# Extra clock-keeping filler matmuls in the tail steps of the TensorE attention pipeline

A Trainium2 kernel in raw Bass, reviewed for correctness before it was run.

## The reference

~~~python
import numpy as np
import jax
import jax.numpy as jnp
def _softmax(x, axis=-1):
    return jax.nn.softmax(x, axis=axis)
def _gelu(x):
    return jax.nn.gelu(x, approximate=True)
def _silu(x):
    return jax.nn.silu(x)
def _sigmoid(x):
    return jax.nn.sigmoid(x)
def _layernorm(x, axis=-1, eps=1e-05):
    m = jnp.mean(x, axis=axis, keepdims=True)
    v = jnp.var(x, axis=axis, keepdims=True)
    return (x - m) / jnp.sqrt(v + eps)
def _scatter_add(tgt, idx, src, axis=0):
    return tgt.at[idx].add(src)
def _segment_sum(src, seg, n):
    return jax.ops.segment_sum(src, seg, n)
kernel_name = 'mk_metaformer_d1_conv_nchw512_r4_29a44b'
def setup_inputs(seed: int=0):
    np.random.seed(seed)
    _w = jnp.asarray
    def _rec_inputs():
        import jax
        import jax.numpy as jnp
        _gk = jax.random.key(seed)
        x = -0.0003482 + 1 * jax.random.normal(jax.random.fold_in(_gk, 1), (4, 128, 24, 24), jnp.float32)
        return x
    x = _rec_inputs()
    def _L0_conv_setup():
        import jax, jax.numpy as jnp
        import numpy as np
        HEADS = 8
        DIM = 128
        SCALE = (DIM // HEADS) ** (-0.5)
        key = jax.random.key(seed)
        k1, k2, k3, k4 = jax.random.split(key, 4)
        B, C, H, W = (4, DIM, 24, 24)
        x = jax.random.normal(k1, (B, C, H, W), dtype=jnp.float32)
        w_qkv = jax.random.normal(k2, (3 * DIM, DIM), dtype=jnp.float32) * DIM ** (-0.5)
        w_out = jax.random.normal(k3, (DIM, DIM), dtype=jnp.float32) * DIM ** (-0.5)
        b_out = jax.random.normal(k4, (DIM,), dtype=jnp.float32) * 0.01
        return {'x': x, 'w_qkv': w_qkv, 'w_out': w_out, 'b_out': b_out}
    _L0_conv_all = _L0_conv_setup()
    _L0_conv_in = {k: v for k, v in _L0_conv_all.items() if k in ('w_qkv', 'w_out', 'b_out')}
    del _L0_conv_all
    def _L0_ffn_setup():
        import jax, jax.numpy as jnp
        import numpy as np
        K = 2
        key = jax.random.key(seed)
        k1, k2, k3, k4 = jax.random.split(key, 4)
        B, L, D, H, E = (8, 256, 128, 256, 16)
        x = jax.random.normal(k1, (B, L, D), dtype=jnp.float32)
        W_gate = jax.random.normal(k2, (D, E), dtype=jnp.float32) * 0.02
        W1 = jax.random.normal(k3, (E, D, H), dtype=jnp.float32) * 0.02
        W2 = jax.random.normal(k4, (E, H, D), dtype=jnp.float32) * 0.02
        return {'x': x, 'W_gate': W_gate, 'W1': W1, 'W2': W2}
    _L0_ffn_all = _L0_ffn_setup()
    _L0_ffn_in = {k: v for k, v in _L0_ffn_all.items() if k in ('W_gate', 'W1', 'W2')}
    del _L0_ffn_all
    return {'x': x, 'L0_conv_w_qkv': _L0_conv_in['w_qkv'], 'L0_conv_w_out': _L0_conv_in['w_out'], 'L0_conv_b_out': _L0_conv_in['b_out'], 'L0_ffn_W_gate': _L0_ffn_in['W_gate'], 'L0_ffn_W1': _L0_ffn_in['W1'], 'L0_ffn_W2': _L0_ffn_in['W2']}
def reference(x, L0_conv_w_qkv, L0_conv_w_out, L0_conv_b_out, L0_ffn_W_gate, L0_ffn_W1, L0_ffn_W2):
    import jax
    import jax.numpy as jnp
    def _L0_conv_ref(x, w_qkv, w_out, b_out):
        import jax, jax.numpy as jnp
        import numpy as np
        HEADS = 8
        DIM = 128
        SCALE = (DIM // HEADS) ** (-0.5)
        b, c, h, w = x.shape
        heads = HEADS
        d = c // heads
        qkv = jnp.einsum('bchw,oc->bohw', x, w_qkv)
        qkv = qkv.reshape(b, 3, heads, d, h, w)
        qkv = jnp.transpose(qkv, (1, 0, 2, 4, 5, 3))
        q, k, v = (qkv[0], qkv[1], qkv[2])
        dots = jnp.einsum('bhxid,bhxjd->bhxij', q, k) * SCALE
        attn = jax.nn.softmax(dots, axis=-1)
        out = jnp.einsum('bhxij,bhxjd->bhxid', attn, v)
        out = jnp.transpose(out, (0, 1, 4, 2, 3)).reshape(b, heads * d, h, w)
        out = jnp.einsum('bchw,oc->bohw', out, w_out) + b_out[None, :, None, None]
        return out
    def _L0_ffn_ref(x, W_gate, W1, W2):
        import jax, jax.numpy as jnp
        import numpy as np
        K = 2
        B, L, D = x.shape
        E = W_gate.shape[1]
        xf = x.reshape(-1, D)
        T = xf.shape[0]
        probs = jax.nn.softmax(xf @ W_gate, axis=-1)
        top_g, top_i = jax.lax.top_k(probs, K)
        gates = jnp.zeros((T, E), dtype=x.dtype).at[jnp.arange(T)[:, None], top_i].set(top_g)
        def step(y, params):
            W1e, W2e, ge = params
            h = jax.nn.gelu(xf @ W1e, approximate=False)
            return (y + ge[:, None] * (h @ W2e), None)
        y0 = jnp.zeros((T, D), dtype=x.dtype)
        y, _ = jax.lax.scan(step, y0, (W1, W2, gates.T))
        return y.reshape(B, L, D)
    def _gn(v, G=32, eps=1e-05):
        B_, C_, H_, W_ = v.shape
        g = v.reshape(B_, G, C_ // G, H_, W_)
        m = jnp.mean(g, axis=(2, 3, 4), keepdims=True)
        s = jnp.var(g, axis=(2, 3, 4), keepdims=True)
        return ((g - m) / jnp.sqrt(s + eps)).reshape(v.shape)
    def _ln_c(v, eps=1e-06):
        m = jnp.mean(v, axis=1, keepdims=True)
        s = jnp.var(v, axis=1, keepdims=True)
        return (v - m) / jnp.sqrt(s + eps)
    def _ln_t(v, eps=1e-05):
        m = jnp.mean(v, axis=-1, keepdims=True)
        s = jnp.var(v, axis=-1, keepdims=True)
        return (v - m) / jnp.sqrt(s + eps)
    def _to_tokens(v):
        B_, C_, H_, W_ = v.shape
        return v.reshape(B_, C_, H_ * W_).transpose(0, 2, 1)
    def _from_tokens(t, like):
        B_, C_, H_, W_ = like.shape
        return t.transpose(0, 2, 1).reshape(B_, C_, H_, W_)
    x = x + _L0_conv_ref(_ln_c(x), L0_conv_w_qkv, L0_conv_w_out, L0_conv_b_out)
    t = _to_tokens(x)
    t = t + _L0_ffn_ref(_ln_t(t), L0_ffn_W_gate, L0_ffn_W1, L0_ffn_W2)
    x = _from_tokens(t, x)
    return x
_drawn_inputs = setup_inputs
def setup_inputs(seed=0):
    import zlib
    import numpy as np
    out = dict(_drawn_inputs(seed))
    spreads = {}
    factors = {'L0_conv_b_out': 5.786, 'L0_ffn_W_gate': 8.0, 'L0_ffn_W1': 8.0, 'L0_ffn_W2': 8.0}
    for name, (base, spread) in spreads.items():
        noise = np.random.default_rng([zlib.crc32(name.encode()), seed]).standard_normal(out[name].shape)
        drawn = base * np.exp(spread * noise) if base else spread * noise
        out[name] = jnp.asarray(drawn.astype(out[name].dtype))
    for name, factor in factors.items():
        out[name] = (out[name] * factor).astype(out[name].dtype)
    return out
~~~

## The kernel before

This version passed the check below.

Parts that the change does not touch are left out, as marked.

~~~python
from contextlib import ExitStack
import numpy as np
import concourse.bass as bass
from concourse import mybir
F32 = mybir.dt.float32
BF16 = mybir.dt.bfloat16
I32 = mybir.dt.int32
U32 = mybir.dt.uint32
ALU = mybir.AluOpType
ACT = mybir.ActivationFunctionType
AX = mybir.AxisListType
P = 128
B, C, H, W = 4, 128, 24, 24
HEADS = 8
HD = C // HEADS
SCALE = HD ** -0.5
E = 16
HID = 256
NHALF = HID // P
EPS_C = 1e-6
EPS_T = 1e-5
TOK = B * H * W
RG = 4
WP = 32
GT = RG * W
NG = 3
CT = NG * GT
CR = NG * RG
NCH = TOK // CT
HF = 2
HQ = HEADS // HF
NP = HEADS // 2
TOPK = 2
TS = 128
CAP = TOK + TS
RW = C + 4
ID, GATE = C, C + 1
NT = (TOPK * TOK + E * (TS - 1)) // TS + 1
XB = 8
WB = 4
HEAD = NT % XB
LOOPS = NT // XB - 1
YROWS = TOPK * TOK
WARM = 10
KEEP = 2
IN_RANGE = "clamped where the tile table is worked out"
SKIP = 8192
def build(nc, x, w_qkv, w_out, b_out, w_gate, w1, w2, out):
    x_v = x.rearrange("b c h w -> c b (h w)")
    out_v = out.rearrange("b c h w -> c b (h w)")
    slots = nc.dram_tensor("slots", (E * CAP, RW), F32, kind="Internal").ap()
    y_rows = nc.dram_tensor("y_rows", (YROWS, C), F32, kind="Internal").ap()
    ctx = ExitStack()
    with ctx:
        def sb(name, shape, dt=F32):
            return ctx.enter_context(nc.sbuf_tensor(name, shape, dt))
        def sem(name):
            return ctx.enter_context(nc.semaphore(name))
# ... lines 59 to 153 left out
        NY = TOK // P
        FB = 4
        YB = [(m, min(m + FB, NY)) for m in range(0, NY, FB)]
# ... lines 157 to 159 left out
        ps = ctx.enter_context(nc.psum_tensor("ps", [P, 8 * 512], F32))
# ... lines 161 to 163 left out
        TL = ps[0:GT, TR_B * 512:TR_B * 512 + NG * (C + E)]
        POS = ps[0:GT, POS_B * 512:POS_B * 512 + NG * E]
        CNT = ps[0:P, POS_B * 512 + 64:POS_B * 512 + 64 + E]
        TAB = ps[0:P, POS_B * 512 + 128:POS_B * 512 + 128 + 3 * NT]
# ... lines 168 to 239 left out
        NCST = 12
        CREDIT = 1
        TPI = 2
# ... lines 243 to 317 left out
        def _(pool):
# ... lines 319 to 325 left out
            pool.wait_ge(s_cst, 3)
            g.affine_select(out=ident[:, :], in_=ident[:, :], compare_op=ALU.not_equal, fill=1.0,
                            base=0, pattern=[[-1, P]], channel_multiplier=1).then_inc(s_cst, 1)
            g.affine_select(out=tri[:, :], in_=tri[:, :], compare_op=ALU.is_ge, fill=1.0,
                            base=0, pattern=[[-1, GT]], channel_multiplier=1).then_inc(s_cst, 1)
            g.affine_select(out=hmask[:, :], in_=hmask[:, :], compare_op=ALU.is_ge, fill=0.0,
                            base=0, pattern=[[-HD, HEADS]], channel_multiplier=1).then_inc(s_cst, 1)
            pool.wait_ge(s_cst, 6)
            g.affine_select(out=hmask[:, :], in_=hmask[:, :], compare_op=ALU.is_ge, fill=0.0,
                            base=HD - 1, pattern=[[HD, HEADS]], channel_multiplier=-1).then_inc(s_cst, 1)
            exact = dict(allow_small_or_imprecise_dtypes=True)
# ... lines 337 to 483 left out
        def _(dve):
# ... lines 485 to 520 left out
            NS = HF * NG * HQ
# ... lines 522 to 646 left out
                if has(n - 1):
                    slot_rows(n - 1, o)
            dve.wait_ge(s_win, 64)
            steps(dve, step)
            step_no = [0]
            def then(*steps_of_one_level):
                for ins in steps_of_one_level:
                    ins.then_inc(s_v, 1)
                    step_no[0] += 1
                dve.wait_ge(s_v, step_no[0])
            dve.wait_ge(s_cnt, 1)
            then(v.tensor_copy(cnt[:, :], CNT),
                 v.tensor_scalar(nt_i[:, :], CNT, float(TS - 1), None, ALU.add))
            then(v.tensor_scalar(nt_i[:, :], nt_i[:, :], TS.bit_length() - 1, None, ALU.logical_shift_right))
            then(v.tensor_copy(nt_f[:, :], nt_i[:, :]))
            then(v.tensor_tensor_scan(ct_f[:, :], one_e[:, :], nt_f[:, :], 0.0, ALU.mult, ALU.add))
            past = facts[:, 0, 1:]
            then(v.tensor_scalar(past, ct_f[:, :], iota_p[:, 0:1], None, ALU.is_le))
            then(v.tensor_tensor(facts[:, 1, 1:], past, nt_f[:, :], ALU.mult),
                 v.tensor_tensor(mine[:, 1:], past[:, 0:E - 1], past[:, 1:], ALU.subtract),
                 v.tensor_scalar(mine[:, 0:1], past[:, 0:1], -1.0, 1.0, ALU.mult, ALU.add))
            then(v.tensor_tensor(facts[:, 2, 1:], mine[:, :], cnt[:, :], ALU.mult))
            then(v.tensor_reduce(sums3[:, :], facts[:, :, :], AX.X, ALU.add))
            expert, first, count = (sums3[:, k:k + 1] for k in range(3))
            then(v.scalar_tensor_tensor(list_row[:, :], first, -float(TS), iota_s[:, :], ALU.mult, ALU.add),
                 v.tensor_scalar(e_c[:, :], expert, float(E - 1), None, ALU.min),
                 v.tensor_scalar(none[:, :], expert, float(E), float(TS), ALU.is_equal, ALU.mult))
            then(v.scalar_tensor_tensor(start[:, :], count, -float(TS), list_row[:, :], ALU.add, ALU.min))
            then(v.tensor_scalar(start[:, :], start[:, :], 0.0, None, ALU.max))
            v.scalar_tensor_tensor(vals[:, 0:1], e_c[:, :], float(CAP), start[:, :], ALU.mult, ALU.add)
            v.tensor_scalar(vals[:, 1:2], e_c[:, :], float(HID + NHALF * C), None, ALU.mult)
            v.tensor_scalar(vals[:, 2:3], list_row[:, :], start[:, 0:1], none[:, 0:1], ALU.subtract,
                            ALU.add).then_inc(s_facts, 1)
            dve.wait_ge(s_tabp, 1)
            v.tensor_copy(offs_i[:, :, :].rearrange("p a t -> p (a t)"), TAB[:, 0:2 * NT]).then_inc(s_tab, 1)
            v.tensor_scalar(skip[:, :], TAB[:, 2 * NT:], iota_p[:, 0:1], float(SKIP), ALU.is_gt,
                            ALU.mult).then_inc(s_tab, 1)
            dve.wait_ge(s_tab, 2)
            def ahead(off, i, j):
                b = j % XB
                dve.wait_ge(s_ld[b], used(i, j))
                if j >= XB:
                    dve.wait_ge(s_ysc[b], used(i, j - XB))
                elif not isinstance(i, int):
                    dve.wait_ge(s_ysc[b], i * 16)
                v.tensor_copy(gate[b][:, :], xs[b][:, GATE:GATE + 1])
                v.tensor_tensor(ret[b][:, :], xs[b][:, ID:ID + 1].bitcast(U32), skip[:, bass.ds(i * XB + j, 1)],
                                ALU.add).then_inc(s_ret, 1)
                v.tensor_copy(we[j % WB][:, :], w_flat[:, bass.ds(off, HID + NHALF * C)]).then_inc(s_we, 1)
            def expert_offsets(t, n):
                return nc.values_load_multi_w_load_instructions(
                    woff[0:1, bass.ds(t, n)], engines=(dve.engine,), min_val=0,
                    max_val=(E - 1) * (HID + NHALF * C), skip_runtime_bounds_check_because=IN_RANGE)[1]
            def gated(i, j):
                dve.wait_ge(s_yp, i * XB + j + 1)
                v.tensor_scalar(y_sb[j % XB][:, :], bank(6 + j % 2, C), gate[j % XB][:, :], None,
                                ALU.mult).then_inc(s_y, 1)
            def run(i, j0, offs):
                for j, off in enumerate(offs):
                    gated(i, j0 + j - 1)
                    ahead(off, i, j0 + j + 2)
            dve.wait_ge(s_wl, 16 * (1 + NHALF))
            w_flat = w_sb[:, :, :].rearrange("p e n -> p (e n)")
            offs = expert_offsets(0, HEAD + 2)
            for j in range(3):
                ahead(offs[j], 0, j)
            run(0, 1, offs[3:])
            with dve.Fori(0, LOOPS) as i:
                run(i, HEAD, expert_offsets(i * XB + HEAD + 2, XB))
            run(0, HEAD + LOOPS * XB, expert_offsets(HEAD + LOOPS * XB + 2, XB - 2))
            for t in range(NT - 3, NT):
                gated(0, t)
            def both(b, n0, n1):
                dve.wait_ge(s_yk[b], 16 * TOPK)
                v.tensor_tensor(ysum[:, n0 * C:n1 * C], yk[:, 0, n0 * C:n1 * C], yk[:, 1, n0 * C:n1 * C],
                                ALU.add).then_inc(s_ys, 1)
            def last_sum(b, n0, n1):
                dve.wait_ge(s_yt, b + 1)
                v.tensor_tensor(fin[:, n0 * P:n1 * P], ps[:, n0 * P:n1 * P], t_sb[:, n0 * P:n1 * P],
                                ALU.add).then_inc(s_fin, 1)
            both(0, *YB[0])
            for b in range(len(YB)):
                if b + 1 < len(YB):
                    both(b + 1, *YB[b + 1])
                last_sum(b, *YB[b])
        @block.tensor
        def _(pe):
            mm = nc.tensor.matmul
            pe.wait_ge(s_cstv, 1)
            for _ in range(WARM):
                mm(bank(7), zeros[:, 0:P], zeros[:, :], start=True, stop=True)
            pe.wait_ge(s_cst, NCST)
            pe.wait_ge(s_win, 64)
            for k in range(3):
                nc.tensor.transpose(ps[:, 512 + k * C:512 + (k + 1) * C], wqkv_sb[:, k, :], ident[:, :])
            nc.tensor.transpose(ps[:, 512 + 3 * C:512 + 4 * C], wout_sb[:, :], ident[:, :]).then_inc(s_wtp, 1)
            pe.wait_ge(s_cstv, 2)
            mm(bank(0, E), cmat[:, :], wg[:, :], start=True, stop=True).then_inc(s_wtp, 1)
            pe.wait_ge(s_wt, 2)
            pe.wait_ge(s_xin[0], 16)
            def centre(k):
                if isinstance(k, int) and k == 2:
                    pe.wait_ge(s_xin[1], 16)
                if not isinstance(k, int) or k > 0:
                    pe.wait_ge(s_q, k)
                mm(bank(XC_Q, CT), cmat[:, :], x_sb[:, bass.ds(k * CT, CT)], start=True,
                   stop=True).then_inc(s_xc, 1)
            def variance(k, c):
                pe.wait_ge(s_sq, k + 1)
                if not isinstance(k, int) or k > 0:
                    pe.wait_ge(s_km, k)
                mm(bank(VAR_K, CT), avg[:, :], sq[c][:, :], start=True, stop=True).then_inc(s_var, 1)
            def query_proj(k, c):
                pe.wait_ge(s_xn, k + 1)
                mm(bank(XC_Q, CT), wT[:, 0, :], xn[c][:, :].rearrange("p (a w) -> p a w", w=WP)[:, :, 0:W],
                   start=True, stop=True).then_inc(s_qp, 1)
            def key_proj(k, c):
                mm(bank(VAR_K, CT), wT[:, 1, :], xn[c][:, :].rearrange("p (a w) -> p a w", w=WP)[:, :, 0:W],
                   start=True, stop=True).then_inc(s_kp, 1)
            def value_rows(k, c):
                if isinstance(k, int) and k == 1:
                    pe.wait_ge(s_vs, 1)
                elif not isinstance(k, int) or k > 1:
                    pe.wait_ge(s_o, k - 1)
                for gr in range(NG):
                    last = mm(ps[:, V_B * 512 + gr * C:V_B * 512 + (gr + 1) * C], xn[c][:, gr * P:(gr + 1) * P],
                              wT[:, 2, :], start=True, stop=True)
                last.then_inc(s_vp, 1)
            def fill(n, k):
                for _ in range(k if isinstance(n, int) and not has(n + 3) else 0):
                    mm(ps[:, POS_B * 512 + 256:(POS_B + 1) * 512], zeros[:, 0:P], zeros[:, 0:256], start=True, stop=True)
            def keep_clock(k):
                pe.wait_ge(s_sub, k + 1)
                for _ in range(KEEP):
                    mm(bank(S0), zeros[:, 0:P], zeros[:, :], start=True, stop=True)
            def scores(k, c, gr):
                if gr == 0:
                    if not isinstance(k, int) or k > 0:
                        pe.wait_ge(s_sub, k)
                    pe.wait_ge(s_q, k + 1)
                    pe.wait_ge(s_km, k + 1)
                    pe.sem_inc(s_carrier, 1)
                for r in range(RG):
                    row = gr * RG + r
                    for f in range(HF):
                        col = (S0 + f) * 512 + gr * HQ * W
                        last = mm(ps[r * 32:(r + 1) * 32, col:col + HQ * W],
                                  qs[c][f * 64:(f + 1) * 64, row * WP:(row + 1) * WP],
                                  km[c][f * 64:(f + 1) * 64, :, row * W:(row + 1) * W],
                                  start=True, stop=True)
                if gr == NG - 1:
                    last.then_inc(s_s, 1)
            def attend_ready(n):
                pe.wait_ge(s_vs, n + 2 if has(n + 1) else n + 1)
                if not isinstance(n, int) or n > 0:
                    pe.wait_ge(s_tl, n)
                    pe.wait_ge(s_pb, n - 1 + CREDIT)
                pe.wait_ge(s_et, n + 1)
                pe.sem_inc(s_carrier, 1)
            def attend(n, c, gr):
                for p in range(NP):
                    for r in range(RG):
                        a0 = (2 * p // HQ) * NG * HQ + gr * HQ + 2 * p % HQ
                        out_ap = av_view[p * 32:(p + 1) * 32, r, :, gr * W:(gr + 1) * W]
                        last = mm(out_ap, vs[c][r * 32:(r + 1) * 32, gr * C + p * 32:gr * C + (p + 1) * 32],
                                  exT[c][r * 32:(r + 1) * 32, a0:a0 + 2, 0:W], start=True, stop=True)
                if gr == NG - 1:
                    last.then_inc(s_av, 1)
            def out_proj(n, c):
                pe.wait_ge(s_o, n + 1)
                mm(bank(PJ_B, CT), wT[:, 3, :],
                   o_sb[c][:, :].rearrange("p (r g i) -> p g r i", r=RG, g=NG), start=True, stop=True).then_inc(s_pj, 1)
            def token_major(n, c):
                pe.wait_ge(s_t, n + 1)
                for gr in range(NG):
                    last = mm(TL[:, gr * (C + E):(gr + 1) * (C + E)], tc[c][:, gr * GT:(gr + 1) * GT],
                              id_wg[:, :], start=True, stop=True)
                last.then_inc(s_lg, 1)
            def places(m):
                pe.wait_ge(s_macc, m + CREDIT)
                pe.wait_ge(s_mt, m + 1)
                for gr in range(NG):
                    col = POS[:, gr * E:(gr + 1) * E]
                    mm(col, ones[:, 0:GT], maccb[:, :], start=True, stop=False)
                    for before in range(gr):
                        mm(col, ones[:, 0:GT], mt[:, before, :], start=False, stop=False)
                    last = mm(col, tri[:, :], mt[:, gr, :], start=False, stop=True)
                last.then_inc(s_pos, 1)
            def counts():
                pe.wait_ge(s_macc, NCH + CREDIT)
                mm(CNT, ones[:, :], maccb[:, :], start=True, stop=True).then_inc(s_cnt, 1)
            def step(n, c):
                o = 1 - c
                if has(n + 1):
                    scores(n + 1, o, 1)
                if has(n + 1):
                    scores(n + 1, o, 2)
                if has(n + 3):
                    centre(n + 3)
                if has(n):
                    attend_ready(n)
                    attend(n, c, 0)
                if has(n):
                    fill(n, 4)
                if has(n + 3):
                    variance(n + 3, o)
                if has(n):
                    attend(n, c, 1)
                if has(n):
                    fill(n, 4)
                if has(n):
                    attend(n, c, 2)
                if has(n + 1):
                    keep_clock(n + 1)
                if has(n + 3):
                    query_proj(n + 3, o)
                if has(n + 3):
                    key_proj(n + 3, o)
                if has(n):
                    out_proj(n, c)
                if has(n + 2):
                    value_rows(n + 2, c)
                if has(n):
                    token_major(n, c)
                if has(n + 2):
                    scores(n + 2, c, 0)
                if has(n - 1):
                    places(n - 1)
                if isinstance(n, int) and n == NCH:
                    counts()
            steps(pe, step)
            pe.wait_ge(s_facts, 1)
            for k in range(3):
                last = mm(TAB[:, k * NT:(k + 1) * NT], vals[0:NT, k:k + 1].broadcast_to([NT, P]),
                          ident[0:NT, 0:NT], start=True, stop=True)
            last.then_inc(s_tabp, 1)
            def rows_T(i, j):
                pe.wait_ge(s_ld[j % XB], used(i, j))
                nc.tensor.transpose(bank(j % 2, TS), xs[j % XB][:, 0:C], ident[:, :]).then_inc(s_trx, 1)
            def hidden(i, j):
                pe.wait_ge(s_we, i * XB + j + 1)
                pe.wait_ge(s_xT, i * XB + j + 1)
                for f in range(NHALF):
                    last = mm(ps[:, (2 + j % 2) * 512 + f * TS:(2 + j % 2) * 512 + (f + 1) * TS],
                              we[j % WB][:, f * P:(f + 1) * P], xT[j % 2][:, :], start=True, stop=True)
                last.then_inc(s_h, 1)
            def outputs(i, j):
                if isinstance(i, int) and j == NT - 1:
                    pe.wait_ge(s_y, NT - 2)
                pe.wait_ge(s_g, i * XB + j + 1)
                for f in range(NHALF):
                    last = mm(bank(6 + j % 2, C), hT[j % 2][:, f, :],
                              we[j % WB][:, HID + f * C:HID + (f + 1) * C], start=(f == 0), stop=(f == NHALF - 1))
                last.then_inc(s_yp, 1)
            def tile(i, j):
                last = isinstance(i, int)
                if not last or j + 2 < NT:
                    rows_T(i, j + 2)
                if not last or j + 1 < NT:
                    hidden(i, j + 1)
                outputs(i, j)
            rows_T(0, 0)
            rows_T(0, 1)
            hidden(0, 0)
            tiles(pe, tile)
            pe.wait_ge(s_y, NT)
            for b, (n0, n1) in enumerate(YB):
                pe.wait_ge(s_ys, b + 1)
                for m in range(n0, n1):
                    last = nc.tensor.transpose(ps[:, m * P:(m + 1) * P], ysum[:, m * C:(m + 1) * C], ident[:, :])
                last.then_inc(s_yt, 1)
_INS = ["x", "L0_conv_w_qkv", "L0_conv_w_out", "L0_conv_b_out", "L0_ffn_W_gate", "L0_ffn_W1", "L0_ffn_W2"]
def kernel(**inputs):
    import concourse.bacc as bacc
    from concourse.bass_utils import run_bass_kernel_spmd
    nc = bacc.Bacc("TRN2", target_bir_lowering=False, num_devices=1)
    arrays, args = {}, []
    for name in _INS:
        a = np.ascontiguousarray(inputs[name])
        arrays[f"in_{name}"] = a
        args.append(nc.dram_tensor(f"in_{name}", a.shape, mybir.dt.from_np(a.dtype), kind="ExternalInput").ap())
    out = nc.dram_tensor("out_x", (B, C, H, W), F32, kind="ExternalOutput").ap()
    build(nc, *args, out)
    r = run_bass_kernel_spmd(nc, [arrays], core_ids=[0])
    return r.results[0]["out_x"]
~~~

## The change

In the last pipeline steps there is no later chunk to centre, normalise or project, so TensorE has gaps in which its clock can fall back. The change issues four more zero-operand filler matmuls per tail step, ahead of the waits that guard the attention-value matmuls, so that the array stays busy while exponentials and evacuations finish. The fillers write an unused part of the positions bank, and nothing reads their result.

~~~diff
--- before.py
+++ after.py
@@ -843,8 +843,10 @@
                     scores(n + 1, o, 2)
                 if has(n + 3):
                     centre(n + 3)
                 if has(n):
+                    fill(n, 4)
+                if has(n):
                     attend_ready(n)
                     attend(n, c, 0)
                 if has(n):
                     fill(n, 4)
~~~

## The check

The check is the build for the chip, then a run in the instruction-level simulator with its race detector on. The run must end, and the outputs must be finite and agree with the reference within bounds. The ways it can end:

A. it passes
B. a data race: two accesses to the same memory (SBUF, PSUM or DRAM) that nothing orders, a PSUM bank conflict among them
C. a semaphore race: a wait that different increments can meet, or an increment or clear that is not ordered with a wait and can change what the wait sees
D. deadlock or hang: instructions wait on each other for ever, whether the build finds the cycle, the simulator stops, or the run times out
E. NaN or inf turns up in an output or on the way
F. wrong values: finite, but they differ from the reference by more than the check allows
G. a read of memory that was never written or still holds another tile's data, or an access out of bounds
H. the build refuses the kernel: no space, an operand or instruction that the hardware rules do not allow, or a check of the builder such as low-precision accumulation
I. the chip stops the program with an error

## The review, before the run

**What runs.** `fill(n, 4)` emits matmuls only when `n` is an integer and `not has(n + 3)`. `NCH` is 2304/288 = 8, so with the `has(n)` guard the new fills appear in steps 5, 6 and 7, twelve matmuls in all. The dynamic loop body gets none.

**Semaphores.** `fill` neither waits nor increments, so every count is unchanged. No wait moves and no deadlock or semaphore race can arise. Queueing filler ahead of `attend_ready` only delays PE.

**Shapes and operands.** The matmul is the existing one: `zeros[:, 0:P]` by 256 columns of zeros, inside one bank. `zeros` was already ready for the warm-up under `s_cstv`.

**Bytes written.** The fill covers columns 256–511 of `POS_B`.
- `POS` is columns 0–47 and `CNT` is 64–79, so neither overlaps.
- `TAB` is 128 to 128+3·52 = 284, so its last 28 columns overlap the fill. `TAB` is written by PE after all steps, in program order behind the fills, and is read only after `s_tabp`. That is safe.

**Written bits.** `start=True` clears the bits of the whole bank but not the data. Each `places` group ends with `stop=True` before any fill, so no partial sum is open. Values survive.

**Bank sharing, the doubtful place.** The fill shares bank `POS_B` and partitions with `POS`, which another engine evacuates. The Trainium skill's page "PSUM — Partial Sum Buffer" says a TensorE write and a Vector or Scalar read in the same bank and quadrant collide even at disjoint columns. Disjoint columns therefore do not close this question; an ordering is needed.

Reader's side:
- In step n−1 PE ends with `places(n - 2)`, whose last matmul does `.then_inc(s_pos, 1)`.
- That increment releases the reader of `POS`. The body of `slot_rows` is not shown, but DVE calls it for chunk n−2 at the end of its own step n−1.
- The finished read is reported through `s_pb`. In `attend_ready(n)` the wait is `pe.wait_ge(s_pb, n - 1 + CREDIT)`. With the credit of 1 removed, that is n−1 evacuations, chunks 0 to n−2. This is what PE needs before it touches the bank again.

PE's side, before the change:
- The first fill of step n came after `attend_ready(n)` and `attend(n, c, 0)`, so `POS(n-2)` had been read.
- `POS(n-1)` is not produced until `places(n - 1)` near the end of step n. The later fills in the step are covered too.

PE's side, after the change:
- Between `places(n - 2)` and the new fill lie only `scores(n + 1, o, 1)` and `scores(n + 1, o, 2)`. The waits in `scores` are under `if gr == 0`, so these two have none. `centre(n + 3)` is absent in the tail.
- Step 5: `places(3)` completes, two unguarded score groups run, then the fill writes `POS_B`. Nothing says that `POS(3)` has been read; `s_pb >= 5` is waited for only afterwards.
- Step 7: `has(8)` is false, so there are no scores. The fill follows `places(5)` directly, just as `s_pos` lets the reader start.

No other wait closes it transitively. The earlier `s_macc` and `s_mt` waits in `places(n - 2)` precede the `s_pos` increment that releases the read. PE cannot have learned of the read's end from them.

**Other banks.** `S0` is guarded in `keep_clock` by `s_sub`. Attention, projection and token-major outputs still sit behind the same waits.

**Numerics.** The filler result is never used. Without the collision the output would be unchanged.

**Least trust.** The new `fill` before `attend_ready(n)`, against the evacuation of `POS(n-2)`. What remains open is whether the detector judges by bank or only by bytes; by bytes there is no overlap.

Chances: A 0.23, B 0.69, C 0.02, D 0.01, E 0.01, F 0.02, G 0.01, H 0.005, I 0.005.

Forecast: B

## The result

The version failed with a data race.

~~~text
PsumBankConflict: PSUM bank conflict (core 0): PE WRITE(ps) and the earlier DVE READ(ps) both use PSUM bank 7, partitions 0-31, and nothing orders them: the earlier instruction is DVE instruction #190 and engine PE is only synchronized with DVE instructions through #187. Two engines may not access one 2048-byte PSUM bank within the same 32-partition quadrant at the same time, reads included and whether or not their bytes overlap (here partitions 0-95 on DVE and 0-127 on PE): the bank is one single-ported RAM per partition and the hardware does not arbitrate. On trn2 the NEFF runs to completion and NRT reports TRAINIUM_NC_ERROR_TYPE_PSUM_COLLISION (NRT_EXEC_COMPLETED_WITH_ERR, code 1004), a colliding read can return corrupted data and a colliding Activation or DVE write is mostly dropped; measured for every pairing of a PE write, an Activation read or write and a DVE read or write in one block, clean across quadrants and across banks. Order the two with a semaphore wait, or put them on different banks. (neuron-cc's scheduler fences such pairs, in a pass concourse does not run; Tile serializes the accesses to each PSUM bank.)
Prior Instruction I-1235 : DVE TensorTensor wait:S[s_pos]>=R[DVE_tmp_1115] out=[dt.float32@posb_set:[[48, 96], [1, 48]]] in=[dt.float32@ps_set+3584:[[4096, 96], [1, 48]], dt.float32@ebase_set:[[16, 96], [0, 3], [1, 16]]] op=AluOpType.add  update:S[s_pb]++1
Current Instruction I-2363 :  PE Matmult out=[dt.float32@ps_set+3840:[[4096, 128], [1, 256]]] in=[dt.bfloat16@zeros_set:[[512, 128], [1, 256]], dt.bfloat16@zeros_set:[[512, 128], [1, 128]]] start_tensor_calc=True stop_tensor_calc=True tile_size=(128, 128) tile_position=(0, 0) 
~~~

## The repair

A later version passed the same check. Against the failing version:

~~~diff
--- before.py
+++ after.py
@@ -838,30 +838,28 @@
             def step(n, c):
                 o = 1 - c
                 if has(n + 1):
                     scores(n + 1, o, 1)
                 if has(n + 1):
                     scores(n + 1, o, 2)
                 if has(n + 3):
                     centre(n + 3)
                 if has(n):
-                    fill(n, 4)
-                if has(n):
                     attend_ready(n)
                     attend(n, c, 0)
                 if has(n):
-                    fill(n, 4)
+                    fill(n, 8)
                 if has(n + 3):
                     variance(n + 3, o)
                 if has(n):
                     attend(n, c, 1)
                 if has(n):
-                    fill(n, 4)
+                    fill(n, 8)
                 if has(n):
                     attend(n, c, 2)
                 if has(n + 1):
                     keep_clock(n + 1)
                 if has(n + 3):
                     query_proj(n + 3, o)
                 if has(n + 3):
                     key_proj(n + 3, o)
                 if has(n):
~~~

## Which parts matter

Each of these was run through the same check:

- only the part of the repair at lines 847 to 848 (from `fill(n, 4)`) of the failing version: passed the check
- only the part of the repair at lines 852 to 852 (from `fill(n, 4)`) of the failing version: failed with a data race, as before
- only the part of the repair at lines 858 to 858 (from `fill(n, 4)`) of the failing version: failed with a data race, as before

## Why

**The fault.** The added lines are the first `fill(n, 4)` under `if has(n):`, placed before `attend_ready(n)`. Each filler matmul writes `ps[:, POS_B * 512 + 256:(POS_B + 1) * 512]`. The tool shows this as a PE write at `ps_set+3840` on 128 partitions. 3840 is 7·512 + 256, so it is the upper half of bank 7.

The other party is a DVE `TensorTensor` that reads `ps_set+3584`, 48 columns on 96 partitions. That is `POS`, at the start of the same bank. The bytes do not overlap, but the bank and the quadrants do, and that is the unit the check uses.

**Order of events.** `NCH` is 2304/288 = 8. With `has(n)` holding, `fill` emits only in steps 5, 6 and 7.

1. PE ends step n−1 with `places(n - 2)`, whose last matmul does `last.then_inc(s_pos, 1)`.
2. That increment releases the DVE read. The tool prints its wait on `s_pos` and its `update:S[s_pb]++1`.
3. PE goes on into step n. `scores(n + 1, o, 1)` and `scores(n + 1, o, 2)` do not wait, because their waits stand under `if gr == 0`. `centre(n + 3)` is absent in these steps. In step 7 the scores are absent too.
4. PE issues the new fill. Only afterwards does `attend_ready(n)` run `pe.wait_ge(s_pb, n - 1 + CREDIT)`.

At n = 5 that wait asks for 5. If the credit is one initial increment, as its name and use suggest, this means four finished reads, chunks 0 to 3. It covers exactly the read that the fill runs past. The tool agrees: the read is DVE instruction #190, and PE is synchronized only through #187.

**The repair.** Removing lines 847 to 848 is the cure, and that part alone passed. It leaves the filler calls as they were in the earlier passing version. Every remaining fill then follows `attend_ready(n)`, so PE has waited on the semaphore that the DVE read itself increments. The next `POS` is written only by `places(n - 1)`, near the end of the step, so no read of the bank is pending at those fills. The access is really ordered; the check is not merely silenced.

The two changes from `fill(n, 4)` to `fill(n, 8)` have nothing to do with the fault. Each alone failed as before, since the early fill was still there. They put filler in places already guarded: 16 matmuls per tail step, against 12 in the failing version and 8 before it.

**Not settled.** The tool printed one finding, so the run does not show how many of the tail steps race. The read's wait value is register-held, which fits a read issued in a loop and so the first tail step, but the DVE code around it is left out. Whether the extra filler gains any time is not shown. Keeping the early fill and moving the `s_pb` wait ahead of it should also order the two (not run).

## On a chip

Yes, it could do harm if the two accesses overlap in time: the Trainium skill's page "PSUM — Partial Sum Buffer" reports that a TensorE write and a VectorE read in one bank and quadrant raise `PSUM_COLLISION`, even at disjoint columns, and that colliding reads mostly return wrong data. Here the wrong data would be the position values in `POS`. That the two would overlap on a chip is not measured, but the code lets them: one `s_pos` increment releases the read while PE runs on towards the fill.

## The review in hindsight

The forecast was right, for the reason the tool gives. The deciding step was to refuse disjoint columns as an answer ("an ordering is needed") and then list what PE passes between `places(n - 2)` and the new fill. That showed that the waits in `scores` belong to `gr == 0` only, and that the `s_pb` wait comes after the fill.

The body of `slot_rows` is left out, so the reader's engine and its `s_pb` increment had to be inferred; the tool confirms both. The 0.23 kept for a pass rested on whether the detector judges by bank or by bytes. The tool text settles it: "reads included and whether or not their bytes overlap". The list of endings already put "a PSUM bank conflict among them" under B, so that doubt could have been smaller. No other flaw was found.

## What to carry to other kernels

A filler or warm-up matmul whose result nobody reads is still a write to a PSUM bank. When one is added or moved, find every other engine that reads or writes any part of that bank in the same quadrants. Check that a wait on the completion of its earlier access stands before the matmul in the issuing engine's program, and that its next access waits for the matmul to finish. Disjoint columns are no protection, and a wait later in the same step does not cover what was placed ahead of it.
